# Cross-attention, expert mixture, decoder block and second expert mixture in float32

A Trainium2 kernel in raw Bass, and a series of changes to it. Each change is traced through the code, then its result is given.

The kernel keeps all sixteen token tiles in `X` and updates them in place through cross-attention, a mixture, a decoder block and a second mixture before `final_store` writes them out. Attention goes by batch and head pair: the PE puts scores in PSUM, VectorE adds the mask and puts negated scores in `SP` and negated maxima in `NEGM`, ScalarE exponentiates, Pool normalises, and the PE transposes and projects. The decoder works in two turns of four batches, with the PSUM banks `P[u]` and `P[4 + u]` for each batch. Normalisation statistics go through `STAT`, `AGGR` and `MV` on VectorE, and Pool raises `RSTD` to a power. Nothing is scheduled automatically: named semaphores order the engines, and also successive VectorE instructions, through counts computed from loop indices.

## The inputs

The reference program's inputs, by name, type and shape:

~~~text
x: float32 [8, 256, 128]
ctx_1024: float32 [8, 256, 128]
mask_BxS2_bf0: bool [8, 256]
g_xattn: float32 [2]
g_ffn: float32 [2]
L0_xattn_Wq: float32 [128, 1024]
L0_xattn_Wk: float32 [128, 1024]
L0_xattn_Wv: float32 [128, 1024]
L0_xattn_Wo: float32 [1024, 128]
L0_xattn_bo: float32 [128]
L0_ffn_W1: float32 [8, 128, 512]
L0_ffn_b1: float32 [8, 512]
L0_ffn_W2: float32 [8, 256, 128]
L0_ffn_b2: float32 [8, 128]
L0_ffn_Wr: float32 [128, 8]
L0_ffn_br: float32 [8]
L1_xattn_w1: float32 [128, 512]
L1_xattn_b1: float32 [512]
L1_xattn_w2: float32 [512, 128]
L1_xattn_b2: float32 [128]
L1_xattn_g1: float32 [128]
L1_xattn_beta1: float32 [128]
L1_xattn_g2: float32 [128]
L1_xattn_beta2: float32 [128]
L1_xattn_g3: float32 [128]
L1_xattn_beta3: float32 [128]
L1_ffn_gate_w: float32 [8, 128]
L1_ffn_w_gate: float32 [8, 128, 256]
L1_ffn_w_up: float32 [8, 128, 256]
L1_ffn_w_down: float32 [8, 256, 128]
~~~

## The kernel

This version passes the check below. Parts that the changes do not touch are left out, as marked.

~~~python
import concourse.bass as bass
from concourse import mybir
from contextlib import ExitStack
f32 = mybir.dt.float32
f32r = mybir.dt.float32r
u8 = mybir.dt.uint8
ALU = mybir.AluOpType
ACT = mybir.ActivationFunctionType
AX = mybir.AxisListType
B, N, D = 8, 256, 128
HEADS, DH = 16, 64
PAIRS = HEADS // 2
INNER = HEADS * DH
E, H = 8, 256
DFF = 512
T = 128
QB = N // T
TILES = B * QB
CH = 4
CHUNKS = TILES // CH
W = CH * T
U = 4
EPS = 1e-5
BIG = 1e30
HUGE = 3e38
def ds(start, size):
    return bass.ds(start, size)
def at_least(eng, sem, value):
    if isinstance(value, int) and value <= 0:
        return
    eng.wait_ge(sem, value)
def waits_alone(eng, const, *waits):
    held = [(sem, value if isinstance(value, int) else eng.to_reg(value)) for sem, value in waits]
    eng.wait_ge(const, 1)
    for sem, value in held:
        at_least(eng, sem, value)
def build(nc, x, ctx_in, mask, g_xattn, g_ffn, Wq, Wk, Wv, Wo, bo, m0_W1, m0_b1, m0_W2, m0_b2, m0_Wr, m0_br,
          w1, b1, w2, b2, g1, beta1, g2, beta2, g3, beta3, m1_gate, m1_wg, m1_wu, m1_wd, out):
    stack = ExitStack()
    with stack:
        def sb(name, shape, dt=f32):
            return stack.enter_context(nc.sbuf_tensor(name, shape, dt))
        def sem(name):
            return stack.enter_context(nc.semaphore(name))
        P = [stack.enter_context(nc.psum_tensor(f"bank{i}", [128, 512], f32)) for i in range(8)]
        X = sb("X", [128, TILES * D])
        MV = sb("MV", [128, TILES, 2])
        RSTD = sb("RSTD", [128, TILES])
        HALF = sb("HALF", [128, TILES])
        STAT = sb("STAT", [128, 8 * 6])
        AGGR = sb("AGGR", [128, 8, 2])
        ident = sb("ident", [128, 128])
        TRI = sb("TRI", [128, 3 * T])
        ZERO = sb("ZERO", [128, N])
        GATE = sb("GATE", [128, 4])
        BC = sb("BC", [128, 8, D])
        ROWS = sb("ROWS", [128, 128])
        COLS = sb("COLS", [128, 128])
        RAW = sb("RAW", [128, 3 * INNER])
        WT = sb("WT", [128, 3 * INNER])
        GHI = sb("GHI", [128, HEADS * D], f32r)
        GLO = sb("GLO", [128, HEADS * D], f32r)
        WVHI = sb("WVHI", [128, INNER], f32r)
        WVLO = sb("WVLO", [128, INNER], f32r)
        WOS = sb("WOS", [128, PAIRS, D])
        WVO = sb("WVO", [128, D])
        MASK = sb("MASK", [128, B * N], u8)
        MB = sb("MB", [128, 3 * T])
        XN = sb("XN", [128, N])
        CS = sb("CS", [128, QB, D])
        XCHI = sb("XCHI", [128, 2 * N], f32r)
        XCLO = sb("XCLO", [128, 2 * N], f32r)
        CBAR = sb("CBAR", [128, 1])
        CBARB = sb("CBARB", [128, 128])
        KHI = [sb(f"KHI{i}", [128, 2 * N], f32r) for i in range(2)]
        KLO = [sb(f"KLO{i}", [128, 2 * N], f32r) for i in range(2)]
        ARENA = sb("ARENA", [128, 6144])
        VB = ARENA[:, 0:2048].rearrange("p (q c) -> p q c", q=QB)
        SP = [ARENA[:, 2048 + 768 * i:2816 + 768 * i] for i in range(2)]
        NEGM = [sb(f"NEGM{i}", [128, 4]) for i in range(2)]
        RSUM = [sb(f"RSUM{i}", [128, 4]) for i in range(2)]
        RCP = [sb(f"RCP{i}", [128, 4]) for i in range(2)]
        PT = [ARENA[:, 3584 + 384 * i:3968 + 384 * i] for i in range(2)]
        OT = ARENA[:, 4352:4608]
        TGBO = sb("TGBO", [128, D])
        FCOL = sb("FCOL", [128, 2])
        GCOL = sb("GCOL", [128, 2])
        XTHI = sb("XTHI", [128, TILES * T], f32r)
        XTLO = sb("XTLO", [128, TILES * T], f32r)
# ... lines 90 to 94 left out
        WRF = sb("WRF", [128, 2 * 128])
        WRHI = sb("WRHI", [128, 2 * 128], f32r)
        WRLO = sb("WRLO", [128, 2 * 128], f32r)
        BRB = sb("BRB", [128, E])
        HT = [ARENA[:, 1024 * k:1024 * (k + 1)].rearrange("p (j t) -> p j t", j=2) for k in range(2)]
        SIL = [ARENA[:, 2048 + W * j:2048 + W * (j + 1)] for j in range(2)]
        ACC = ARENA[:, 3072:3584]
        XNS = [ARENA[:, 3584 + W * k:3584 + W * (k + 1)] for k in range(2)]
        LTS = [ARENA[:, 4608 + W * k:4608 + W * (k + 1)] for k in range(2)]
        LG = sb("LG", [128, TILES * E])
        RANK = sb("RANK", [128, TILES, E])
        RT = [sb(f"RT{k}", [128, TILES, E]) for k in range(4)]
        RV = [sb(f"RV{k}", [128, TILES]) for k in range(6)]
        WGT = sb("WGT", [128, TILES * E])
        WSL = sb("WSL", [128, CH * E])
        WTS = sb("WTS", [E, W])
        L1W1 = sb("L1W1", [128, DFF])
        L1W2 = sb("L1W2", [128, DFF // 128, D])
        UP = ARENA[:, 0:2048]
        YS = ARENA[:, 2048:3072]
        CU = ARENA[:, 3072:4096].rearrange("p (u q d) -> p u q d", u=U, q=QB)
        YR = ARENA[:, 4096:6144]
        UNEG = sb("UNEG", [128, U * QB])
        USUM = sb("USUM", [128, U * QB])
        URCP = sb("URCP", [128, U * QB])
        YT = RAW[:, 0:U * 512]
        UPT = WT[:, 0:U * 512]
        HL = WT
        block = stack.enter_context(nc.Block())
        S = {}
        def s(name):
            if name not in S:
                S[name] = sem(name)
            return S[name]
        for name in ("x_loaded proj_loaded wo_loaded rows_loaded bcast_loaded mask_loaded gates_loaded wr_loaded "
                     "w2_loaded l1w_loaded out_stored pool_const ident_ready rows_zero wrf_zero "
                     "stat_done aggr_done mv_done veps_ready rstd_ready gate_ready cbar_sum "
                     "wt_ready wt_act wt_dve cols_ready cols_done g_ready ghi_done glo_done wvo_ready wvo_done wr_split wr_act wv_act wv_dve "
                     "xn_ready c_loaded xct_ready xchi_done xclo_done mb_ready cbar_done "
                     "kp_ready khi_done klo_done v_ready v_done s0_ready s1_ready neg_done exp_done recip_done norm_done "
                     "ta_ready tb_ready pta_done ptb_done ot_ready ot_done acc_ready tail_chain tail_done "
                     "w1raw_loaded w1hi_split w1lo_split w1raw_loaded1 w1hi_split1 w1lo_split1").split():
            s(name)
        W1_LOADS = {0: 1, 1: 2}
        xt = x.rearrange("b (q p) d -> p (b q) d", p=T)
        outt = out.rearrange("b (q p) d -> p (b q) d", p=T)
        ctxt = ctx_in.rearrange("b (q p) d -> p (b q) d", p=T)
        def row(v):
            return v.rearrange("(a n) -> a n", a=1)
# ... lines 144 to 158 left out
        BCASTS = 10 * 16
        bK, bV, bS0, bS1, bO, bA = P[0], P[1], P[2], P[3], P[6], P[7]
        bT = (P[4], P[5])
        def pe_proj(pe, b, hp):
            n = b * PAIRS + hp
            if hp == 0:
                pe.wait_ge(s("xclo_done"), b + 1)
            at_least(pe, s("klo_done"), n)
            for h in range(2):
                g = ds((2 * hp + h) * D, D)
# ... lines 169 to 171 left out
            if hp % 2 == 0:
                at_least(pe, s("v_done"), b * (PAIRS // 2) + hp // 2)
                cols = ds(hp * 128, 256)
                for q in range(QB):
# ... lines 176 to 179 left out
        def pe_scores(pe, b, hp):
# ... lines 181 to 184 left out
            def first_keys(t):
                return t[:, :].rearrange("p (h k) -> p h k", h=2)[:, :, 0:T]
            q0, q1 = ds(N, T), ds(N + T, T)
            o0 = bS0[:, 0:2 * T].rearrange("p (h k) -> p h k", h=2)
            for k, (l, r) in enumerate(((XCHI, kh), (XCHI, kl), (XCLO, kh))):
                last = pe.matmul(o0, l[:, q0], first_keys(r), start=k == 0, stop=k == 2)
            last.then_inc(s("s0_ready"), 1)
            for k, (l, r) in enumerate(((XCHI, kh), (XCHI, kl), (XCLO, kh))):
                last = pe.matmul(bS1[:, :], l[:, q1], r[:, :], start=k == 0, stop=k == 2)
            last.then_inc(s("s1_ready"), 1)
        def pe_transpose_probs(pe, b, hp):
            n = b * PAIRS + hp
            pe.wait_ge(s("norm_done"), n + 1)
            p = SP[hp % 2]
            for h, ready, done in ((0, "ta_ready", "pta_done"), (1, "tb_ready", "ptb_done")):
                at_least(pe, s(done), n)
                for k, c in enumerate((h * T, 2 * T + h * N, 2 * T + h * N + T)):
                    last = pe.transpose(bT[h][:, k * T:(k + 1) * T], p[:, c:c + T], ident[:, :])
                last.then_inc(s(ready), 1)
# ... lines 204 to 217 left out
        def pe_uniform(pe, b):
            at_least(pe, s("tail_done"), b)
            pe.wait_ge(s("cbar_done"), b + 1)
            pe.matmul(bA[:, N:N + D], CBARB[:, :], WVO[:, :], start=True, stop=True, skip_group_check=True)
        def pe_project(pe, b, hp):
            n = b * PAIRS + hp
            pe.wait_ge(s("ot_done"), n + 1)
            for q in range(QB):
                last = pe.matmul(bA[:, q * D:(q + 1) * D], OT[:, q * T:(q + 1) * T], WOS[:, hp, :], start=False,
                                 stop=hp == PAIRS - 1, skip_group_check=True)
            if hp == PAIRS - 1:
                last.then_inc(s("acc_ready"), 1)
        def pe_attention(pe, b, first):
            pe.wait_ge(s("xn_ready"), b + 1)
            pe.wait_ge(s("c_loaded"), 16 * (b + 1))
# ... lines 233 to 258 left out
        def act_k_hi(act, b, hp):
            n = b * PAIRS + hp
            act.wait_ge(s("kp_ready"), n + 1)
            act.activation(KHI[hp % 2][:, :], bK[:, :], ACT.Copy).then_inc(s("khi_done"), 1)
        def act_v(act, b, hp):
            act.wait_ge(s("v_ready"), b * (PAIRS // 2) + hp // 2 + 1)
            act.activation(VB[:, :, hp * 128:hp * 128 + 256], bV[:, :].rearrange("p (q c) -> p q c", q=QB),
                           ACT.Copy).then_inc(s("v_done"), 1)
        def act_out(act, b, hp):
            act.wait_ge(s("ot_ready"), b * PAIRS + hp + 1)
            act.activation(OT[:, :], bO[:, 0:N], ACT.Copy).then_inc(s("ot_done"), 1)
        BLOCKS = ((0, T, 0), (T, T, 1), (2 * T, N, 2), (2 * T + N, N, 3))
        def act_attention(act, b, first):
            act.wait_ge(s("xct_ready"), b + 1)
            act.activation(XCHI[:, :], bK[:, :], ACT.Copy).then_inc(s("xchi_done"), 1)
# ... lines 274 to 290 left out
        def dve_k_lo(dve, b, hp):
            n = b * PAIRS + hp
            dve.wait_ge(s("khi_done"), n + 1)
            dve.tensor_tensor(KLO[hp % 2][:, :], bK[:, :], KHI[hp % 2][:, :].bitcast(f32), ALU.subtract
                              ).then_inc(s("klo_done"), 1)
        def dve_probs(dve, b, hp):
            n = b * PAIRS + hp
            for h, ready, done in ((0, "ta_ready", "pta_done"), (1, "tb_ready", "ptb_done")):
                dve.wait_ge(s(ready), n + 1)
                dve.tensor_copy(PT[h][:, :], bT[h][:, 0:3 * T]).then_inc(s(done), 1)
        def dve_tail(dve, b):
            c = s("tail_chain")
            base = b * 4 + 2
            tok = ds(b * N, N)
            dve.tensor_tensor(X[:, tok].rearrange("p (q d) -> p q d", q=QB), X[:, tok].rearrange("p (q d) -> p q d", q=QB),
                              TGBO[:, :].unsqueeze(1).to_broadcast([128, QB, D]), ALU.add).then_inc(c, 1)
            dve.wait_ge(s("acc_ready"), b + 1)
            dve.wait_ge(c, base + 1)
            for q in range(QB):
                xq = X[:, ds(b * N + q * D, D)]
                i = dve.scalar_tensor_tensor(out=xq, in0=bA[:, q * D:(q + 1) * D], scalar=GCOL[:, q:q + 1], in1=xq,
                                             op0=ALU.mult, op1=ALU.add)
            i.then_inc(c, 1)
            dve.wait_ge(c, base + 2)
            for q in range(QB):
                xq = X[:, ds(b * N + q * D, D)]
# ... lines 317 to 319 left out
        def dve_flags(dve, b):
            c = s("tail_chain")
            at_least(dve, s("tail_done"), b)
            dve.wait_ge(s("neg_done"), 4 * (b * PAIRS) + 4)
            dve.tensor_scalar(FCOL[:, :], NEGM[0][:, 0:4:2], BIG / 10, GATE[:, 0:1], ALU.is_ge, ALU.mult).then_inc(c, 1)
            dve.wait_ge(c, b * 4 + 1)
            dve.tensor_scalar(GCOL[:, :], FCOL[:, :], -1.0, GATE[:, 0:1], ALU.mult, ALU.add).then_inc(c, 1)
        def dve_attention(dve, b, first):
            at_least(dve, s("xct_ready"), b)
            for q in range(QB):
                i = dve.tensor_scalar(XN[:, q * D:(q + 1) * D], X[:, ds(b * N + q * D, D)],
                                      MV[:, ds(b * QB + q, 1), 0:1].rearrange("p a c -> p (a c)"),
                                      RSTD[:, ds(b * QB + q, 1)], ALU.subtract, ALU.mult)
            i.then_inc(s("xn_ready"), 1)
            at_least(dve, s("neg_done"), 4 * b * PAIRS)
            for lo, n, k in ((0, T, 0), (T, N, 0)):
                i = dve.scalar_tensor_tensor(out=MB[:, lo:lo + n], in0=MASK[:, ds(b * N, n)], scalar=-BIG,
                                             in1=TRI[:, lo:lo + n], op0=ALU.mult, op1=ALU.add)
            i.then_inc(s("mb_ready"), 1)
            dve.wait_ge(s("xchi_done"), b + 1)
            at_least(dve, s("cbar_done"), b)
            dve.reduce_sum(CBAR[:, :], bK[:, 0:N], AX.X).then_inc(s("cbar_sum"), 1)
            dve.tensor_tensor(XCLO[:, :], bK[:, :], XCHI[:, :].bitcast(f32), ALU.subtract).then_inc(s("xclo_done"), 1)
            if not first:
                dve_probs(dve, b - 1, PAIRS - 1)
            dve_k_lo(dve, b, 0)
            for hp in range(PAIRS):
                n = b * PAIRS + hp
                k = hp % 2
                waits_alone(dve, s("ident_ready"), (s("tb_ready"), n - 1), (s("mb_ready"), b + 1), (s("s0_ready"), n + 1))
                for c, w, i in BLOCKS:
                    if i == 2:
                        waits_alone(dve, s("ident_ready"), (s("s1_ready"), n + 1))
                    bank, bc = (bS0, c) if i < 2 else (bS1, c - 2 * T)
                    m = MB[:, 0:T] if i < 2 else MB[:, T:3 * T]
                    dve.tensor_tensor_reduce(out=SP[k][:, c:c + w], in0=bank[:, bc:bc + w], in1=m, scale=-1.0, scalar=HUGE,
                                             op0=ALU.add, op1=ALU.min, accum_out=NEGM[k][:, i:i + 1]
                                             ).then_inc(s("neg_done"), 1)
                if hp == 0:
                    if not first:
                        dve_tail(dve, b - 1)
                    dve_flags(dve, b)
                if hp == 1:
                    dve.wait_ge(s("cbar_sum"), b + 1)
                    dve.tensor_scalar(CBARB[:, :], ZERO[:, 0:128], 1.0, CBAR[:, 0:1], ALU.mult, ALU.add
                                      ).then_inc(s("cbar_done"), 1)
                if hp >= 1:
                    dve_probs(dve, b, hp - 1)
                dve.wait_ge(s("exp_done"), 4 * (n + 1))
                dve.reciprocal(RCP[k][:, :], RSUM[k][:, :]).then_inc(s("recip_done"), 1)
                if hp < PAIRS - 1:
                    dve_k_lo(dve, b, hp + 1)
        def pool_attention(pool, b):
            for hp in range(PAIRS):
                n = b * PAIRS + hp
                k = hp % 2
                waits_alone(pool, s("ident_ready"), (s("recip_done"), n + 1))
                for c, w, i in BLOCKS:
                    last = pool.tensor_scalar(SP[k][:, c:c + w], SP[k][:, c:c + w], RCP[k][:, i:i + 1], 1.0,
                                              ALU.mult, ALU.mult)
                last.then_inc(s("norm_done"), 1)
                w1e = ds(b * 2 * H, 2 * H)
                if hp == 2:
                    pool.wait_ge(s("w1raw_loaded"), 16 * (b + 1))
                    pool.tensor_copy(W1HI[:, w1e], W1RAW[:, :]).then_inc(s("w1hi_split"), 1)
                if hp == 5:
                    pool.wait_ge(s("w1hi_split"), b + 1)
                    pool.tensor_tensor(W1LO[:, w1e], W1RAW[:, :], W1HI[:, w1e].bitcast(f32), ALU.subtract
                                       ).then_inc(s("w1lo_split"), 1)
        STATS = [0]
        def dve_stats(dve, src):
            base = STATS[0]
            STATS[0] += TILES // 4
            with dve.Fori(0, TILES // 4) as i:
                waits_alone(dve, s("ident_ready"), (s("aggr_done"), base + i))
                for j in range(4):
                    l = dve.bn_stats(STAT[:, j * 6:(j + 1) * 6], src[:, ds(i * 4 * D + j * D, D)])
                l.then_inc(s("stat_done"), 1)
                waits_alone(dve, s("ident_ready"), (s("stat_done"), base + i + 1), (s("mv_done"), base + i))
                for j in range(4):
                    l = dve.bn_aggr(AGGR[:, j, :], STAT[:, j * 6:(j + 1) * 6])
                l.then_inc(s("aggr_done"), 1)
                waits_alone(dve, s("ident_ready"), (s("aggr_done"), base + i + 1))
                dve.tensor_copy(MV[:, ds(i * 4, 4), :], AGGR[:, 0:4, :]).then_inc(s("mv_done"), 1)
            dve_veps(dve)
        VEPS = [0]
        def dve_veps(dve):
            dve.wait_ge(s("mv_done"), STATS[0])
            dve.tensor_scalar(RSTD[:, :], MV[:, :, 1], EPS, None, ALU.add).then_inc(s("veps_ready"), 1)
            VEPS[0] += 1
            dve.wait_ge(s("rstd_ready"), VEPS[0])
        RST = [0]
        def pool_rstd(pool):
            RST[0] += 1
            pool.wait_ge(s("veps_ready"), RST[0])
            pool.tensor_tensor(RSTD[:, :], RSTD[:, :], HALF[:, :], ALU.pow).then_inc(s("rstd_ready"), 1)
        for m in range(2):
            for name in ("n_ready xt_ready xthi_done xtlo_done lt_ready lt_done lg_ready lg_done route exp_ready "
# ... lines 418 to 420 left out
        def dve_route(dve, m):
            c = s(f"m{m}_route")
            step = [0]
            def then(i):
                i.then_inc(c, 1)
                step[0] += 1
                dve.wait_ge(c, step[0])
            lg = LG[:, :].rearrange("p (t e) -> p t e", e=E)
            full = [128, TILES, E]
            def over(v):
                return v[:, :].unsqueeze(2).to_broadcast(full)
# ... lines 432 to 445 left out
            dve.wait_ge(s(f"m{m}_exp_ready"), 1)
            then(dve.tensor_scalar(RV[5][:, :], RV[4][:, :], 1.0, None, ALU.add))
            then(dve.reciprocal(RV[5][:, :], RV[5][:, :]))
            then(dve.tensor_tensor(RV[4][:, :], RV[4][:, :], RV[5][:, :], ALU.mult))
# ... lines 450 to 454 left out
        DIFF_STEP = 12
# ... lines 456 to 525 left out
        def pe_mixture(pe, m):
# ... lines 527 to 549 left out
            with pe.Fori(0, CHUNKS) as c:
# ... lines 551 to 561 left out
                def down(e):
                    pe.wait_ge(q("h_done"), 2 * (steps + e) + 2)
                    done = c * (E + 1 - m) + e - 1 + (1 - m)
                    if e >= 2:
                        pe.wait_ge(q("acc_chain"), done)
                    for t in range(CH):
                        for j in range(2):
                            l = pe.matmul(P[4 + e % 2][:, t * D:(t + 1) * D], HT[e % 2][:, j, t * T:(t + 1) * T],
                                          W2S[m][:, (2 * e + j) * D:(2 * e + j + 1) * D], start=j == 0, stop=j == 1)
                    l.then_inc(q("y_ready"), 1)
                for e in range(E):
                    for j in range(2):
                        pe.wait_ge(q("h_done"), 2 * (steps + e - 1) + j + 1) if e else \
                            pe.wait_ge(q("chunk_done"), c)
                        for bank, col, ready in ((P[2 * j], j, "up_a"), (P[2 * j + 1], 2 + j, "up_g")):
# ... lines 577 to 613 left out
        TURNS = B // U
        def decoder_loads(sp):
            with sp.Fori(0, TURNS) as i:
                sp.wait_ge(s("dres_done"), (TURNS + i) * U)
                sp.dma_start(CU[:, :, :, :].rearrange("p u q d -> p (u q) d"), ctxt[:, ds(i * U * QB, U * QB), :]
                             ).then_inc(s("d_loaded"), 16)
        def final_store(sp):
            for c in range(CHUNKS):
                sp.wait_ge(s("m1_chunk_done"), c + 1)
                sp.dma_start(outt[:, c * CH:(c + 1) * CH, :], X[:, c * W:(c + 1) * W].rearrange("p (t d) -> p t d", d=D)
                             ).then_inc(s("out_stored"), 16)
            sp.wait_ge(s("out_stored"), 16 * CHUNKS)
        SC = float(D) ** -0.5
        def dve_apply(dve, src, i, gamma, beta):
            c = s("dchain")
            for t in range(U * QB):
                tile = i * U * QB + t
                l = dve.tensor_scalar(YS[:, t * D:(t + 1) * D], src[:, ds(tile * D, D)],
                                      MV[:, ds(tile, 1), 0:1].rearrange("p a c -> p (a c)"),
                                      RSTD[:, ds(tile, 1)], ALU.subtract, ALU.mult)
                if gamma is None and t % QB == QB - 1:
                    l.then_inc(s("dy_ready"), 1)
            if gamma is not None:
                l.then_inc(c, 1)
                for u in range(U):
                    y = YS[:, u * N:(u + 1) * N].rearrange("p (q d) -> p q d", d=D)
                    if u == 0:
                        dve_linked(dve, i)
                    l = dve.tensor_tensor(y, y, BC[:, gamma, :].unsqueeze(1).to_broadcast([128, QB, D]), ALU.mult)
                l.then_inc(c, 1)
                dve_linked(dve, i)
                for u in range(U):
                    y = YS[:, u * N:(u + 1) * N].rearrange("p (q d) -> p q d", d=D)
                    dve.tensor_tensor(y, y, BC[:, beta, :].unsqueeze(1).to_broadcast([128, QB, D]), ALU.add
                                      ).then_inc(s("dy_ready"), 1)
        LINK = [0, 0, 0]
        def dve_linked(dve, i):
            LINK[1] += 1
            dve.wait_ge(s("dchain"), LINK[0] + i * LINK[2] + LINK[1])
        def dve_decoder(dve):
            dve_stats(dve, X)
            for stage in range(2):
                cross = stage == 1
                LINK[1], LINK[2] = 0, (3 if cross else 1)
                keys = N if cross else T
                base = stage * B
                if cross:
                    dve_veps(dve)
                with dve.Fori(0, TURNS) as i:
                    n0 = base + i * U
                    dve.wait_ge(s("dav_ready"), n0)
                    if cross:
                        dve_apply(dve, YR, i, 1, 2)
                    else:
                        dve_apply(dve, X, i, None, None)
                    for u in range(U):
                        waits_alone(dve, s("ident_ready"), (s("ds_ready"), n0 + u + 1))
                        for q in range(QB):
                            lo, n = (q * N, N) if cross else ((0, T) if q == 0 else (T, N))
                            m = ZERO[:, :] if cross else TRI[:, lo:lo + n]
                            k = u * QB + q
                            dve.tensor_tensor_reduce(out=UP[:, u * 512 + lo:u * 512 + lo + n], in0=P[u][:, lo:lo + n],
                                                     in1=m, scale=-SC, scalar=HUGE, op0=ALU.add, op1=ALU.min,
                                                     accum_out=UNEG[:, k:k + 1]).then_inc(s("dneg_done"), 1)
                    for u in range(U):
                        w = 512 if cross else 3 * T
                        dve.wait_ge(s("dt_ready"), n0 + u + 1)
                        dve.tensor_copy(UPT[:, u * 512:u * 512 + w], P[4 + u][:, 0:w]).then_inc(s("dpt_done"), 1)
                    dve.wait_ge(s("dexp_done"), 2 * (n0 + U))
                    dve.reciprocal(URCP[:, :], USUM[:, :]).then_inc(s("dchain"), 1)
                    dve_linked(dve, i)
                    for u in range(U):
                        dve.wait_ge(s("dav_ready"), n0 + u + 1)
                        for q in range(QB):
                            k = u * QB + q
                            tile = i * U * QB + k
                            l = dve.scalar_tensor_tensor(out=YR[:, ds(tile * D, D)], in0=P[u][:, q * D:(q + 1) * D],
                                                         scalar=URCP[:, k:k + 1], in1=YS[:, k * D:(k + 1) * D],
                                                         op0=ALU.mult, op1=ALU.add)
                        l.then_inc(s("dres_done"), 1)
                    dve_turn_stats(dve, i, (s("dres_done"), n0 + U))
                    assert LINK[1] == LINK[2], LINK
                LINK[0] += TURNS * LINK[2]
            dve_veps(dve)
            LINK[1], LINK[2] = 0, 3
            with dve.Fori(0, TURNS) as i:
                dve.wait_ge(s("dfin"), i * U)
                dve_apply(dve, YR, i, 3, 4)
                dve.wait_ge(s("dy_ready"), 2 * B + (i + 1) * U)
                for u in range(U):
                    y = YS[:, u * N:(u + 1) * N].rearrange("p (q d) -> p q d", d=D)
                    dve.wait_ge(s("dyt_ready"), 2 * B + i * U + u + 1)
                    l = dve.tensor_tensor(y, y, BC[:, 7, :].unsqueeze(1).to_broadcast([128, QB, D]), ALU.add)
                l.then_inc(s("dchain"), 1)
                dve_linked(dve, i)
                for u in range(U):
                    dve.wait_ge(s("dff_ready"), i * U + u + 1)
                    dve.tensor_tensor(YR[:, ds((i * U + u) * N, N)], P[4 + u][:, 0:N], YS[:, u * N:(u + 1) * N], ALU.add
                                      ).then_inc(s("dfin"), 1)
                dve_turn_stats(dve, i, (s("dfin"), (i + 1) * U))
                assert LINK[1] == LINK[2], LINK
            dve_veps(dve)
            fc = s("dcnt")
            dve.tensor_scalar(BC[:, 5, :], BC[:, 5, :], GATE[:, 1:2], None, ALU.mult)
            dve.tensor_scalar(BC[:, 6, :], BC[:, 6, :], GATE[:, 1:2], None, ALU.mult).then_inc(fc, 1)
            dve.wait_ge(fc, 1)
            with dve.Fori(0, TURNS) as i:
                for t in range(U * QB):
                    tile = i * U * QB + t
                    l = dve.tensor_scalar(YS[:, t * D:(t + 1) * D], YR[:, ds(tile * D, D)],
                                          MV[:, ds(tile, 1), 0:1].rearrange("p a c -> p (a c)"),
                                          RSTD[:, ds(tile, 1)], ALU.subtract, ALU.mult)
                l.then_inc(fc, 1)
                dve.wait_ge(fc, i * 4 + 2)
                full = [128, U * QB, D]
                y = YS[:, :].rearrange("p (t d) -> p t d", d=D)
                xs = X[:, ds(i * U * N, U * N)]
                dve.tensor_tensor(y, y, BC[:, 5, :].unsqueeze(1).to_broadcast(full), ALU.mult).then_inc(fc, 1)
                dve.wait_ge(fc, i * 4 + 3)
                dve.tensor_tensor(y, y, BC[:, 6, :].unsqueeze(1).to_broadcast(full), ALU.add).then_inc(fc, 1)
                dve.wait_ge(fc, i * 4 + 4)
                dve.tensor_tensor(xs, xs, YS[:, :], ALU.add).then_inc(fc, 1)
                dve.wait_ge(fc, i * 4 + 5)
        def dve_turn_stats(dve, i, written):
            base = STATS[0]
            waits_alone(dve, s("ident_ready"), written)
            for t in range(U * QB):
                l = dve.bn_stats(STAT[:, t * 6:(t + 1) * 6], YR[:, ds((i * U * QB + t) * D, D)])
            l.then_inc(s("stat_done"), 1)
            waits_alone(dve, s("ident_ready"), (s("stat_done"), base + i + 1))
            for t in range(U * QB):
                l = dve.bn_aggr(AGGR[:, t, :], STAT[:, t * 6:(t + 1) * 6])
            l.then_inc(s("aggr_done"), 1)
            waits_alone(dve, s("ident_ready"), (s("aggr_done"), base + i + 1))
            dve.tensor_copy(MV[:, ds(i * U * QB, U * QB), :], AGGR[:, :, :]).then_inc(s("mv_done"), 1)
            dve.wait_ge(s("mv_done"), base + i + 1)
            STATS[0] = base + TURNS
        def pe_decoder(pe):
            for stage in range(2):
                cross = stage == 1
                base = stage * B
                with pe.Fori(0, TURNS) as i:
                    n0 = base + i * U
                    if cross:
                        pe.wait_ge(s("d_loaded"), 16 * (i + 1))
                    pe.wait_ge(s("dres_done"), n0)
                    for u in range(U):
                        pe.wait_ge(s("dy_ready"), n0 + u + 1)
                        for k in range(QB):
                            l = pe.transpose(P[u][:, k * T:(k + 1) * T], YS[:, u * N + k * D:u * N + (k + 1) * D], ident[:, :])
# ... lines 764 to 767 left out
                    for u in range(U):
                        pe.wait_ge(s("dyt_done"), n0 + u + 1)
                        yt = YT[:, u * 512:(u + 1) * 512]
                        for q in range(QB):
                            lo, n = (q * N, N) if cross else ((0, T) if q == 0 else (T, N))
                            keys = yt[:, N:2 * N] if cross else yt[:, 0:n]
                            l = pe.matmul(P[u][:, lo:lo + n], yt[:, q * T:(q + 1) * T], keys, start=True, stop=True)
                        l.then_inc(s("ds_ready"), 1)
                    for u in range(U):
                        pe.wait_ge(s("dexp_done"), 2 * (n0 + u + 1))
                        blocks = 4 if cross else 3
                        for k in range(blocks):
                            l = pe.transpose(P[4 + u][:, k * T:(k + 1) * T], UP[:, u * 512 + k * T:u * 512 + (k + 1) * T],
                                             ident[:, :])
                        l.then_inc(s("dt_ready"), 1)
                    for u in range(U):
                        pe.wait_ge(s("dpt_done"), n0 + u + 1)
                        for q in range(QB):
                            ks = range(QB) if cross else range(q + 1)
                            for k in ks:
                                blk = 2 * q + k if cross else q + k
                                v = CU[:, u, k, :] if cross else YS[:, u * N + k * D:u * N + (k + 1) * D]
                                l = pe.matmul(P[u][:, q * D:(q + 1) * D],
                                              UPT[:, u * 512 + blk * T:u * 512 + (blk + 1) * T], v,
                                              start=k == 0, stop=k == ks[-1])
                        l.then_inc(s("dav_ready"), 1)
            hc = DFF // 128
            with pe.Fori(0, TURNS) as i:
                pe.wait_ge(s("dres_done"), 2 * B)
                pe.wait_ge(s("dfin"), i * U)
                for u in range(U):
                    pe.wait_ge(s("dy_ready"), 2 * B + i * U + u + 1)
# ... lines 800 to 822 left out
        def UP_HL(c):
            return UP[:, c - 4 * W:c - 4 * W + T]
        def act_decoder(act):
            for stage in range(2):
                cross = stage == 1
                base = stage * B
                with act.Fori(0, TURNS) as i:
                    n0 = base + i * U
                    w = 512 if cross else N
                    for u in range(U):
                        act.wait_ge(s("dyt_ready"), n0 + u + 1)
                        act.activation(YT[:, u * 512:u * 512 + w], P[u][:, 0:w], ACT.Copy).then_inc(s("dyt_done"), 1)
                    for u in range(U):
                        for q in range(QB):
                            k = u * QB + q
                            lo, n = (q * N, N) if cross else ((0, T) if q == 0 else (T, N))
                            act.wait_ge(s("dneg_done"), 2 * n0 + k + 1)
                            p = UP[:, u * 512 + lo:u * 512 + lo + n]
                            act.activation(p, p, ACT.Exp, bias=UNEG[:, k:k + 1], scale=-1.0,
# ... lines 842 to 882 left out
            def attention_loads(b):
                at_least(sp, s("xct_ready"), b)
                sp.dma_start(CS[:, :, :], ctxt[:, ds(b * QB, QB), :]).then_inc(s("c_loaded"), 16)
                at_least(sp, s("w1lo_split"), b)
                sp.dma_start(W1RAW[:, :], m0_W1.rearrange("e d h -> d e h")[:, ds(b, 1), :].rearrange("d e h -> d (e h)")
                             ).then_inc(s("w1raw_loaded"), 16)
# ... lines 889 to 894 left out
        def _(pool):
# ... lines 896 to 905 left out
            pool.affine_select(out=ident[:, :], in_=ident[:, :], compare_op=ALU.not_equal, fill=1.0, base=0,
                               pattern=[[-1, 128]], channel_multiplier=1).then_inc(s("ident_ready"), 1)
            pool.affine_select(out=TRI[:, 0:T], in_=TRI[:, 0:T], compare_op=ALU.is_ge, fill=-BIG, base=0,
                               pattern=[[-1, T]], channel_multiplier=1)
            pool.affine_select(out=TRI[:, T:3 * T], in_=TRI[:, T:3 * T], compare_op=ALU.is_ge, fill=-BIG, base=T,
                               pattern=[[-1, N]], channel_multiplier=1).then_inc(s("ident_ready"), 1)
            pool_rstd(pool)
            pool_attention(pool, 0)
# ... lines 914 to 923 left out
        def _(act):
            act_loads(act)
            act.wait_ge(s("gates_loaded"), 32)
            act.activation(GATE[:, :], GATE[:, :], ACT.Tanh).then_inc(s("gate_ready"), 1)
            for g in (0, 2, 4):
                act.wait_ge(s("wt_ready"), g + 1)
# ... lines 930 to 946 left out
        def _(dve):
            dve.wait_ge(s("x_loaded"), 16 * CHUNKS)
            dve.wait_ge(s("pool_const"), 3)
            dve_stats(dve, X)
            dve.wait_ge(s("ident_ready"), 2)
            for g in (1, 3, 5):
                dve.wait_ge(s("wt_ready"), g + 1)
# ... lines 954 to 964 left out
            dve.wait_ge(s("wvo_ready"), 1)
            dve.tensor_scalar(WVO[:, :], P[4][:, 0:D], 1.0 / N, None, ALU.mult).then_inc(s("wvo_done"), 1)
            dve.wait_ge(s("cols_ready"), 1)
            dve.tensor_copy(COLS[:, :], P[6][:, 0:128]).then_inc(s("cols_done"), 1)
# ... lines 969 to 973 left out
            dve.wait_ge(s("bcast_loaded"), BCASTS)
            dve.wait_ge(s("gate_ready"), 1)
            dve.tensor_scalar(TGBO[:, :], BC[:, 0, :], GATE[:, 0:1], None, ALU.mult).then_inc(s("wr_split"), 1)
            dve.wait_ge(s("wr_split"), 2)
            dve.wait_ge(s("mask_loaded"), 16)
# ... lines 979 to 988 left out
        def _(pe):
            pe.wait_ge(s("ident_ready"), 1)
            pe.wait_ge(s("proj_loaded"), 48)
            for g in range(6):
# ... lines 993 to 1030 left out
            pe_decoder(pe)
            pe.wait_ge(s("dfin"), B)
            pe.wait_ge(s("w1lo_split1"), E)
            pe_mixture(pe, 1)
_ARGS = ['x', 'ctx_1024', 'mask_BxS2_bf0', 'g_xattn', 'g_ffn', 'L0_xattn_Wq', 'L0_xattn_Wk', 'L0_xattn_Wv',
# ... lines 1036 to 1039 left out
def kernel(**inputs):
# ... lines 1041 to 1046 left out
    for name in _ARGS:
        a = np.ascontiguousarray(inputs[name])
        arrays[f"in_{name}"] = a
        args.append(nc.dram_tensor(f"in_{name}", a.shape, mb.dt.from_np(a.dtype), kind="ExternalInput").ap())
    out = nc.dram_tensor("out_x", (B, N, D), f32, kind="ExternalOutput").ap()
# ... lines 1052 to 1055 left out
~~~

## The check

Each version is built for the chip and then run in the instruction-level simulator with its race detector on. The run must end, and the outputs must be finite and agree with the reference within bounds. A version can fail by a data race (a PSUM bank conflict among them), a semaphore race, a deadlock, NaN or inf, wrong values, a read of memory that it has not written, or a refusal by the build. The simulator fills memory that was never written with NaN and refuses most reads of bytes that still belong to an earlier tile.

## Change 1, to the kernel above

~~~diff
--- before.py
+++ after.py
@@ -388,23 +388,21 @@
                                        ).then_inc(s("w1lo_split"), 1)
         STATS = [0]
         def dve_stats(dve, src):
-            base = STATS[0]
-            STATS[0] += TILES // 4
+            k = STATS[0]
+            STATS[0] += 1
             with dve.Fori(0, TILES // 4) as i:
-                waits_alone(dve, s("ident_ready"), (s("aggr_done"), base + i))
+                dve.wait_ge(s("aggr_done"), k * (TILES // 4) + i)
                 for j in range(4):
                     l = dve.bn_stats(STAT[:, j * 6:(j + 1) * 6], src[:, ds(i * 4 * D + j * D, D)])
                 l.then_inc(s("stat_done"), 1)
-                waits_alone(dve, s("ident_ready"), (s("stat_done"), base + i + 1), (s("mv_done"), base + i))
+                dve.wait_ge(s("stat_done"), k * (TILES // 4) + i + 1)
                 for j in range(4):
-                    l = dve.bn_aggr(AGGR[:, j, :], STAT[:, j * 6:(j + 1) * 6])
+                    l = dve.bn_aggr(MV[:, ds(i * 4 + j, 1), :].rearrange("p a c -> p (a c)"), STAT[:, j * 6:(j + 1) * 6])
                 l.then_inc(s("aggr_done"), 1)
-                waits_alone(dve, s("ident_ready"), (s("aggr_done"), base + i + 1))
-                dve.tensor_copy(MV[:, ds(i * 4, 4), :], AGGR[:, 0:4, :]).then_inc(s("mv_done"), 1)
-            dve_veps(dve)
+            dve.wait_ge(s("aggr_done"), (k + 1) * (TILES // 4))
+            dve_veps(dve, k)
         VEPS = [0]
-        def dve_veps(dve):
-            dve.wait_ge(s("mv_done"), STATS[0])
+        def dve_veps(dve, k=None):
             dve.tensor_scalar(RSTD[:, :], MV[:, :, 1], EPS, None, ALU.add).then_inc(s("veps_ready"), 1)
             VEPS[0] += 1
             dve.wait_ge(s("rstd_ready"), VEPS[0])
~~~

The change makes `dve_stats` write `bn_aggr` results straight into `MV`, drops its `AGGR` copy and `mv_done` increments, counts calls in `STATS`, and removes the `mv_done` wait from `dve_veps`. Two things are to be checked: whether the `STATS[0]` base in `dve_turn_stats` matches the counts `stat_done`, `aggr_done` and `mv_done` actually reach, and whether every `MV` write completes before `dve_veps` reads it.

`dve_stats` now adds 1 to `STATS[0]` per call, while each call makes `TILES // 4` = 4 trips, each raising `stat_done` and `aggr_done` once. After c calls `STATS[0]` is c and both semaphores stand at 4c. `dve_turn_stats` still reads `base = STATS[0]` as a count of increments. In its first turn eight `bn_stats` write `STAT`, then the wait asks `stat_done` for c + 1. `dve_decoder` has called `dve_stats` itself, so c is at least 1 and 4c already reaches c + 1. The first `bn_aggr` therefore reads `STAT[:, 0:6]` unordered after the `bn_stats` that writes it. The Trainium skill's VectorE page says the drain between operations does not make such a read safe.

`mv_done` is a second fault: the copy in `dve_stats` is gone, so the first turn supplies one increment and waits for c + 1. That wait stands after the `STAT` read, which is met first.

In the `dve_stats` calls before the first `dve_turn_stats`, `aggr_done` at `(k + 1) * (TILES // 4)` covers all `MV` writes. `STAT` is the buffer that races.

Verdict: it fails with a data race.

Result: the version failed with a data race.

~~~text
RaceCondition: Single-core race (core 0)
READ(STAT) without proper synchronization with prior op WRITE(STAT) which is DVE instruction #1276, but this READ is only synchronized with DVE instructions through #1275.
Prior Instruction I-2669 : DVE BNStats wait:S[dres_done]>=R[DVE_tmp_2586] out=[dt.float32@STAT_set:[[48, 128], [1, 6]]] in=[dt.float32@ARENA_set:R[DVE_tmp_2612][[6144, 128], [1, 128]]] 
Current Instruction I-2681 : DVE BNStatsAggregate wait:S[stat_done]>=R[DVE_tmp_2677] out=[dt.float32@AGGR_set:[[16, 128], [1, 2]]] in=[dt.float32@STAT_set:[[48, 128], [1, 6]]] 
~~~

## Change 2, to the kernel above

~~~diff
--- before.py
+++ after.py
@@ -29,11 +29,8 @@
     if isinstance(value, int) and value <= 0:
         return
     eng.wait_ge(sem, value)
-def waits_alone(eng, const, *waits):
-    held = [(sem, value if isinstance(value, int) else eng.to_reg(value)) for sem, value in waits]
-    eng.wait_ge(const, 1)
-    for sem, value in held:
-        at_least(eng, sem, value)
+def alone(eng, sem):
+    eng.wait_ge(sem, 1)
 def build(nc, x, ctx_in, mask, g_xattn, g_ffn, Wq, Wk, Wv, Wo, bo, m0_W1, m0_b1, m0_W2, m0_b2, m0_Wr, m0_br,
           w1, b1, w2, b2, g1, beta1, g2, beta2, g3, beta3, m1_gate, m1_wg, m1_wu, m1_wd, out):
     stack = ExitStack()
@@ -346,10 +343,16 @@
             for hp in range(PAIRS):
                 n = b * PAIRS + hp
                 k = hp % 2
-                waits_alone(dve, s("ident_ready"), (s("tb_ready"), n - 1), (s("mb_ready"), b + 1), (s("s0_ready"), n + 1))
+                at_least(dve, s("tb_ready"), n - 1 if hp or not first else 0)
+                if hp == 0:
+                    dve.wait_ge(s("mb_ready"), b + 1)
                 for c, w, i in BLOCKS:
+                    if i == 0:
+                        dve.wait_ge(s("s0_ready"), n + 1)
+                        alone(dve, s("ident_ready"))
                     if i == 2:
-                        waits_alone(dve, s("ident_ready"), (s("s1_ready"), n + 1))
+                        dve.wait_ge(s("s1_ready"), n + 1)
+                        alone(dve, s("ident_ready"))
                     bank, bc = (bS0, c) if i < 2 else (bS1, c - 2 * T)
                     m = MB[:, 0:T] if i < 2 else MB[:, T:3 * T]
                     dve.tensor_tensor_reduce(out=SP[k][:, c:c + w], in0=bank[:, bc:bc + w], in1=m, scale=-1.0, scalar=HUGE,
@@ -373,7 +376,8 @@
             for hp in range(PAIRS):
                 n = b * PAIRS + hp
                 k = hp % 2
-                waits_alone(pool, s("ident_ready"), (s("recip_done"), n + 1))
+                pool.wait_ge(s("recip_done"), n + 1)
+                alone(pool, s("ident_ready"))
                 for c, w, i in BLOCKS:
                     last = pool.tensor_scalar(SP[k][:, c:c + w], SP[k][:, c:c + w], RCP[k][:, i:i + 1], 1.0,
                                               ALU.mult, ALU.mult)
@@ -391,15 +395,18 @@
             base = STATS[0]
             STATS[0] += TILES // 4
             with dve.Fori(0, TILES // 4) as i:
-                waits_alone(dve, s("ident_ready"), (s("aggr_done"), base + i))
+                dve.wait_ge(s("aggr_done"), base + i)
+                alone(dve, s("ident_ready"))
                 for j in range(4):
                     l = dve.bn_stats(STAT[:, j * 6:(j + 1) * 6], src[:, ds(i * 4 * D + j * D, D)])
                 l.then_inc(s("stat_done"), 1)
-                waits_alone(dve, s("ident_ready"), (s("stat_done"), base + i + 1), (s("mv_done"), base + i))
+                dve.wait_ge(s("stat_done"), base + i + 1)
+                dve.wait_ge(s("mv_done"), base + i)
+                alone(dve, s("ident_ready"))
                 for j in range(4):
                     l = dve.bn_aggr(AGGR[:, j, :], STAT[:, j * 6:(j + 1) * 6])
                 l.then_inc(s("aggr_done"), 1)
-                waits_alone(dve, s("ident_ready"), (s("aggr_done"), base + i + 1))
+                dve.wait_ge(s("aggr_done"), base + i + 1)
                 dve.tensor_copy(MV[:, ds(i * 4, 4), :], AGGR[:, 0:4, :]).then_inc(s("mv_done"), 1)
             dve_veps(dve)
         VEPS = [0]
@@ -667,7 +674,8 @@
                     else:
                         dve_apply(dve, X, i, None, None)
                     for u in range(U):
-                        waits_alone(dve, s("ident_ready"), (s("ds_ready"), n0 + u + 1))
+                        dve.wait_ge(s("ds_ready"), n0 + u + 1)
+                        alone(dve, s("ident_ready"))
                         for q in range(QB):
                             lo, n = (q * N, N) if cross else ((0, T) if q == 0 else (T, N))
                             m = ZERO[:, :] if cross else TRI[:, lo:lo + n]
@@ -691,7 +699,8 @@
                                                          scalar=URCP[:, k:k + 1], in1=YS[:, k * D:(k + 1) * D],
                                                          op0=ALU.mult, op1=ALU.add)
                         l.then_inc(s("dres_done"), 1)
-                    dve_turn_stats(dve, i, (s("dres_done"), n0 + U))
+                    dve.wait_ge(s("dres_done"), n0 + U)
+                    dve_turn_stats(dve, i)
                     assert LINK[1] == LINK[2], LINK
                 LINK[0] += TURNS * LINK[2]
             dve_veps(dve)
@@ -710,7 +719,8 @@
                     dve.wait_ge(s("dff_ready"), i * U + u + 1)
                     dve.tensor_tensor(YR[:, ds((i * U + u) * N, N)], P[4 + u][:, 0:N], YS[:, u * N:(u + 1) * N], ALU.add
                                       ).then_inc(s("dfin"), 1)
-                dve_turn_stats(dve, i, (s("dfin"), (i + 1) * U))
+                dve.wait_ge(s("dfin"), (i + 1) * U)
+                dve_turn_stats(dve, i)
                 assert LINK[1] == LINK[2], LINK
             dve_veps(dve)
             fc = s("dcnt")
@@ -734,17 +744,18 @@
                 dve.wait_ge(fc, i * 4 + 4)
                 dve.tensor_tensor(xs, xs, YS[:, :], ALU.add).then_inc(fc, 1)
                 dve.wait_ge(fc, i * 4 + 5)
-        def dve_turn_stats(dve, i, written):
+        def dve_turn_stats(dve, i):
             base = STATS[0]
-            waits_alone(dve, s("ident_ready"), written)
+            alone(dve, s("ident_ready"))
             for t in range(U * QB):
                 l = dve.bn_stats(STAT[:, t * 6:(t + 1) * 6], YR[:, ds((i * U * QB + t) * D, D)])
             l.then_inc(s("stat_done"), 1)
-            waits_alone(dve, s("ident_ready"), (s("stat_done"), base + i + 1))
+            dve.wait_ge(s("stat_done"), base + i + 1)
+            alone(dve, s("ident_ready"))
             for t in range(U * QB):
                 l = dve.bn_aggr(AGGR[:, t, :], STAT[:, t * 6:(t + 1) * 6])
             l.then_inc(s("aggr_done"), 1)
-            waits_alone(dve, s("ident_ready"), (s("aggr_done"), base + i + 1))
+            dve.wait_ge(s("aggr_done"), base + i + 1)
             dve.tensor_copy(MV[:, ds(i * U * QB, U * QB), :], AGGR[:, :, :]).then_inc(s("mv_done"), 1)
             dve.wait_ge(s("mv_done"), base + i + 1)
             STATS[0] = base + TURNS
~~~

The change replaces `waits_alone` with direct `wait_ge` calls, most followed by an `ident_ready` wait through `alone`, and moves the first wait of `dve_turn_stats` to its callers. Two things are to be checked: whether `tb_ready` and the single `mb_ready` wait at `hp == 0` still order every use of `SP[k]` and `MB`, and whether `STAT`, `AGGR` and `YR` keep each producer wait they had.

Head pair n writes `SP[k]` with k = hp % 2, so the earlier owner is pair n - 2. The PE raises `tb_ready` once per pair, on the last of six transposes of `SP`, and PE operations complete in program order. A count of n - 1 thus means pair n - 2 has been read. Only the first batch's first two pairs have no positive count to wait for, and neither has an earlier owner. `MB` gets two writes per batch, the second raising `mb_ready`. The wait for `b + 1` precedes all eight pairs' reductions in one VectorE stream, and the next rewrite waits for `neg_done` at `4 * b * PAIRS`.

In `dve_stats`, `STAT` keeps `aggr_done` at base + i and `stat_done` at base + i + 1. `AGGR` keeps `mv_done` at base + i and `aggr_done` at base + i + 1. `dve_turn_stats` keeps all three of its counts. For `YR`, four increments per turn bring `dres_done` to `n0 + U` and `dfin` to `(i + 1) * U`. Both waits now stand immediately before the call, so every read keeps its producer.

Verdict: it passes the check.

Result: the version passed the check.

## Change 3, to the kernel above

~~~diff
--- before.py
+++ after.py
@@ -346,10 +346,14 @@
             for hp in range(PAIRS):
                 n = b * PAIRS + hp
                 k = hp % 2
-                waits_alone(dve, s("ident_ready"), (s("tb_ready"), n - 1), (s("mb_ready"), b + 1), (s("s0_ready"), n + 1))
+                at_least(dve, s("tb_ready"), n - 1 if hp or not first else 0)
+                if hp == 0:
+                    dve.wait_ge(s("mb_ready"), b + 1)
                 for c, w, i in BLOCKS:
+                    if i == 0:
+                        dve.wait_ge(s("s0_ready"), n + 1)
                     if i == 2:
-                        waits_alone(dve, s("ident_ready"), (s("s1_ready"), n + 1))
+                        dve.wait_ge(s("s1_ready"), n + 1)
                     bank, bc = (bS0, c) if i < 2 else (bS1, c - 2 * T)
                     m = MB[:, 0:T] if i < 2 else MB[:, T:3 * T]
                     dve.tensor_tensor_reduce(out=SP[k][:, c:c + w], in0=bank[:, bc:bc + w], in1=m, scale=-1.0, scalar=HUGE,
~~~

The change replaces both `waits_alone` calls in `dve_attention` with direct waits, drops `ident_ready` there, and waits on `mb_ready` only at `hp == 0`. Two things are to be checked: whether `tb_ready` reaches the count that frees `SP[k]` before each rewrite, the first head pairs included, and whether one `mb_ready` wait per `b` orders the `MB` writes before the reads of all head pairs.

Pair n rewrites the `SP[k]` that pair n - 2 used, and the PE raises `tb_ready` once per pair after its last transpose of that buffer. The required count is n - 1. In the first batch, pairs 0 and 1 open `SP[0]` and `SP[1]`, so nothing has to be freed. From the third pair on, `dve_probs` one iteration earlier has itself waited for `tb_ready` at n - 1. At the start of a later batch, `dve_probs(dve, b - 1, PAIRS - 1)` waits for 8b, which covers the 8b - 1 and 8b that pairs 0 and 1 need. Every rewrite therefore follows the transposes, and no wait asks for a count out of reach.

`MB` is written by two `scalar_tensor_tensor` instructions, the second raising `mb_ready` to b + 1. The wait at `hp == 0` stands before the first reduction, and the other seven pairs follow it in VectorE's strict FIFO queue. The reductions read `bS0`, `bS1` and `MB`. The banks keep `s0_ready` and `s1_ready` at n + 1, and `ident_ready` orders none of the three.

Verdict: it passes the check.

Result: the version passed the check.

## Change 4, to the kernel above

~~~diff
--- before.py
+++ after.py
@@ -667,7 +667,7 @@
                     else:
                         dve_apply(dve, X, i, None, None)
                     for u in range(U):
-                        waits_alone(dve, s("ident_ready"), (s("ds_ready"), n0 + u + 1))
+                        dve.wait_ge(s("ds_ready"), n0 + u + 1)
                         for q in range(QB):
                             lo, n = (q * N, N) if cross else ((0, T) if q == 0 else (T, N))
                             m = ZERO[:, :] if cross else TRI[:, lo:lo + n]
~~~

The change replaces the `waits_alone` call ahead of the decoder's `tensor_tensor_reduce` with a direct wait on `ds_ready`, dropping the `ident_ready` wait there. Two things are to be checked: whether the wait for `n0 + u + 1` on `ds_ready` holds each read of `P[u]` until its score matmuls finish, and whether `TRI` and `ZERO` are already complete for this engine without the `ident_ready` wait.

For each u the PE issues two score matmuls, q = 0 and q = 1, into two ranges of `P[u]`, and puts `l.then_inc(s("ds_ready"), 1)` on the second. The TensorE page of the Trainium skill states that matmuls complete in program order, so this increment covers both. `base` is 8 per stage and `n0` adds 4 per turn, while a stage raises `ds_ready` 2 * 4 = 8 times. The increment for this u is number n0 + u + 1. The wait for that count stands before both `tensor_tensor_reduce` reads of `P[u]`.

Pool raises `ident_ready` after `ident` and again after the `affine_select` into `TRI[:, T:3 * T]`. Each Pool core takes its instructions in order, so the second increment also covers `TRI[:, 0:T]`. `dve.wait_ge(s("ident_ready"), 2)` is the fourth statement of the VectorE body, after two other waits and the first `dve_stats`. The removed wait asked only for 1. Whatever order it gave `TRI` or `ZERO` is contained in the wait for 2.

Verdict: it passes the check.

Result: the version passed the check.
